# A change to a kernel

A Trainium2 kernel in raw Bass for eight cores. Each change is traced through the code before it is run; then its result is given, and at the end why.

## The inputs

From the reference program:

~~~python
kernel_name = 'mk_recurrent_d2_jaxref_r8_1193d6'
~~~

The reference program's inputs, by name, type and shape, before any split over the cores:

~~~text
L0_attn_x: float32 [2, 1024, 128]
L0_attn_wq: float32 [128, 128]
L0_attn_wk: float32 [128, 128]
L0_attn_wv: float32 [128, 128]
L0_attn_wo: float32 [128, 128]
L0_ffn_w_gate: float32 [352, 128]
L0_ffn_w_up: float32 [352, 128]
L0_ffn_w_down: float32 [128, 352]
L1_attn_w_qkvb: float32 [3088, 128]
L1_attn_w_o: float32 [128, 1024]
L1_attn_ln_g: float32 [128]
L1_attn_ln_b: float32 [128]
L1_ffn_Wr: float32 [128, 4]
L1_ffn_br: float32 [4]
L1_ffn_W1: float32 [4, 128, 512]
L1_ffn_b1: float32 [4, 512]
L1_ffn_W2: float32 [4, 512, 128]
L1_ffn_b2: float32 [4, 128]
~~~

## The kernel

This version passes the check below. Parts that the changes do not touch are left out, as marked.

~~~python
import concourse.bass as bass
from concourse import mybir
from contextlib import ExitStack
CORES = 8
P = 128
SEQS, SEQ, D = 2, 1024, 128
BLOCKS = SEQ // P
HALF = SEQ // 2
HB = BLOCKS // 2
CHUNKS = 4
CHUNK_TILES = [[(i, t) for i in (2 * n, 2 * n + 1) for t in range(SEQS)] for n in range(CHUNKS)]
DVE_TILES = (2, 1, 1, 0)
HEADS, DH = 16, 64
HD = HEADS * DH
FF0 = 352
BLK = 16
EXPERTS, FF1, TOPK = 4, 512, 2
# ... lines 18 to 26 stand in the diff
SCALE1 = float(DH) ** -0.5
def recurrent_d2_kernel(nc, x, w_attn0, w_gate_up, w_down, rope, w_qkvb, w_o, rows, w1, b1, w2, b2, out):
    fp32 = mybir.dt.float32
    i32 = mybir.dt.int32
    ALU = mybir.AluOpType
    ACT = mybir.ActivationFunctionType
    X_AX = mybir.AxisListType.X
# ... lines 34 to 36 left out
    with ctx:
        def sb(name, shape, dt=fp32):
            return ctx.enter_context(nc.sbuf_tensor(name, shape, dt))
        def pb(name, shape):
            return ctx.enter_context(nc.psum_tensor(name, shape, fp32))
        def sem(name):
            return ctx.enter_context(nc.semaphore(name))
        X = sb("X", [P, BLOCKS, SEQS, D])
        XN_ROPE = sb("XN_ROPE", [P, 4 * SEQ])
        XNT = sb("XNT", [P, SEQS, BLOCKS, P])
        KCS = sb("KCS", [P, 2, SEQS, SEQ])
        PRT = sb("PRT", [P, 2, SEQS, SEQ])
        XN = XN_ROPE[:, 0:2 * SEQ].rearrange("p (i t d) -> p i t d", i=BLOCKS, t=SEQS)
        ROPE = XN_ROPE[:, 2 * SEQ:4 * SEQ].rearrange("p (m s) -> p m s", m=2)
        KC, KS = KCS[:, 0, :, :], KCS[:, 1, :, :]
        PR, PT = PRT[:, 0, :, :], PRT[:, 1, :, :]
        WA = sb("WA", [P, 6, D])
        WVO = sb("WVO", [P, D])
        WGU_ALL = sb("WGU", [P, 2 * 3 * D])
        WGU = WGU_ALL[:, :].rearrange("p (n c k) -> p n c k", n=2, c=3)
        WD = sb("WD", [P, FF0])
        WGUT = sb("WGUT", [P, 2, FF0])
        WDT = sb("WDT", [P, 3, D])
        WB = sb("WB", [P, NB])
        W1 = sb("W1", [P, EXPERTS * FF1])
        WO = sb("WO", [P, HD // P, D])
        ROWS = sb("ROWS", [P, 2 * D + EXPERTS])
        B1 = sb("B1", [P, NF])
        W2 = sb("W2", [P, NF, D])
        B2 = sb("B2", [EXPERTS, D])
        gwT = sb("gwT", [EXPERTS, SEQS, P])
        ident = sb("ident", [P, P])
        lower = sb("lower", [P, EXPERTS, EXPERTS])
# ... lines 70 to 76 left out
        QP = sb("QP", [P, 2, 2, SEQS, P])
        QR = sb("QR", [P, 2, SEQS, P])
        KRAW = sb("KRAW", [P, 2, SEQS, 2 * P])
# ... lines 80 to 99 left out
        x1 = sb("x1", [P, SEQS, D])
# ... lines 101 to 105 left out
        x1T = sb("x1T", [P, SEQS, P])
        sm = sb("sm", [P, SEQS, SMALL])
        tb = sb("tb", [P, SEQS, HEADS])
        sig = sb("sig", [P, SEQS, HEADS])
        lg = sb("lg", [P, SEQS, EXPERTS])
        lmax = sb("lmax", [P, SEQS])
        ls = sb("ls", [P, SEQS, EXPERTS])
        lexp = sb("lexp", [P, SEQS, EXPERTS])
        gt = sb("gt", [P, SEQS, EXPERTS, EXPERTS])
        eq = sb("eq", [P, SEQS, EXPERTS, EXPERTS])
        rank = sb("rank", [P, SEQS, EXPERTS])
        wsel = sb("wsel", [P, SEQS, EXPERTS])
        wsum = sb("wsum", [P, SEQS])
        gw = sb("gw", [P, SEQS, EXPERTS])
# ... lines 120 to 126 stand in the diff
        dots = sb("dots", [P, 4, HEADS])
        nd = sb("nd", [P, 4, HEADS])
        zz = sb("zz", [P, 3, HEADS])
        rz = sb("rz", [P, 3, HEADS])
        cc = sb("cc", [P, 10, HEADS])
        V0 = sb("V0", [P, HD])
        OX = sb("OX", [P, HD])
        OV = WB[:, 0:2 * HD].rearrange("p (t c) -> p t c", t=SEQS)
        OT = XNT
        hT = sb("hT", [P, 4, SEQS * P])
        HT_SLOTS = [hT[:, k, :] for k in range(4)] + [KRAW[:, k // 2, k % 2, :] for k in range(4)]
        mo = sb("mo", [P, 2, SEQS, D])
        tm = sb("tm", [P, SEQS, D])
        gm = sb("gm", [P, SEQS, D])
        gscale, gbias = QP[:, 1, 0, :, :], QP[:, 1, 1, :, :]
        y1 = sb("y1", [P, SEQS, D])
        st2 = sb("st2", [P, SEQS, 6])
        mv2 = sb("mv2", [P, SEQS, 2])
# ... lines 145 to 147 left out
        R0 = pb("R0", [P, 1024])
        R1 = pb("R1", [P, 1024])
        HH = pb("HH", [P, 1024])
        YY = pb("YY", [P, 1024])
        XT_SLOTS = (R0[:, 0:512], R0[:, 512:1024], R1[:, 0:512], R1[:, 512:1024])
        K_SLOTS = (HH[:, 512:1024], YY[:, 0:512], R0[:, 0:512], R0[:, 512:1024])
        S_SLOTS = (R1, HH)
# ... lines 155 to 164 stand in the diff
        wb_in, w1_in, b1_in, w2_in = sem("wb_in"), sem("w1_in"), sem("b1_in"), sem("w2_in")
        wo_in, b2_in, rows_in = sem("wo_in"), sem("b2_in"), sem("rows_in")
        ident_zeroed, const_ready = sem("ident_zeroed"), sem("const_ready")
        dve_step = sem("dve_step")
        var_ready, rstd_ready, nmr_ready = sem("var_ready"), sem("rstd_ready"), sem("nmr_ready")
        xn_dve, xn_act = sem("xn_dve"), sem("xn_act")
        xnT_done, xnT_ready = sem("xnT_done"), sem("xnT_ready")
        wvo_done, wvo_ready = sem("wvo_done"), sem("wvo_ready")
        q_done, q_prod, qr_ready = sem("q_done"), sem("q_prod"), sem("qr_ready")
        k_done, k_copied, kc_ready, ks_ready = sem("k_done"), sem("k_copied"), sem("kc_ready"), sem("ks_ready")
        xq_ready, xqT_done, xqT_copied = sem("xq_ready"), sem("xqT_done"), sem("xqT_copied")
        wgate_quant, wguT_done, wguT_copied = sem("wgate_quant"), sem("wguT_done"), sem("wguT_copied")
        wup_inv, wup_mult, wup_exp, wup_step, wup_quant = (sem(f"wup_{n}") for n in ("inv", "mult", "exp", "step", "quant"))
        wd_inv, wd_mult, wd_exp, wd_quant = sem("wd_inv"), sem("wd_mult"), sem("wd_exp"), sem("wd_quant")
        wd_step = sem("wd_step")
        wdT_done, wdT_copied = sem("wdT_done"), sem("wdT_copied")
        scores_done, nmax_ready, p_ready = sem("scores_done"), sem("nmax_ready"), sem("p_ready")
        pT_done, pT_copied = sem("pT_done"), sem("pT_copied")
        at_done, at_copied, s_done = sem("at_done"), sem("at_copied"), sem("s_done")
        gu_done, gate_tanh, h_read, hq_ready = sem("gu_done"), sem("gate_tanh"), sem("h_read"), sem("hq_ready")
# ... lines 185 to 201 stand in the diff
        def by_head(ap):
            return ap.rearrange("p (h d) -> p h d", d=DH)
        def by_seq(ap):
            return ap.rearrange("p (t k) -> p t k", t=SEQS)
        def flat(ap):
            return ap.rearrange("p t d -> p (t d)")
        @block.sync
        def _(sp):
# ... lines 210 to 214 left out
            sp.dma_start(WB[:, :], w_qkvb).then_inc(wb_in, 16)
            sp.dma_start(W1[:, :].rearrange("p (e f) -> p e f", e=EXPERTS), w1.rearrange("e d f -> d e f")).then_inc(w1_in, 16)
            sp.dma_start(ROWS[:, :], rows).then_inc(rows_in, 16)
            sp.dma_start(B1[:, :], b1).then_inc(b1_in, 16)
            sp.dma_start(B2[:, :], b2).then_inc(b2_in, 16)
# ... lines 220 to 226 left out
        def _(pool):
            gp = nc.gpsimd
# ... lines 229 to 237 left out
            def chunk_rstd(n):
                cols = slice(4 * n, 4 * n + 4)
# ... lines 240 to 248 left out
            def fp4_rounded(w, q, b, exp_ready, step, done):
# ... lines 250 to 252 left out
                gp.tensor_tensor(w, w, e, ALU.add).then_inc(step, 1)
                pool.wait_ge(step, 1)
                gp.tensor_tensor(w, w, e, ALU.subtract).then_inc(step, 1)
                pool.wait_ge(step, 2)
                gp.tensor_tensor(blocked, blocked, q[1][:, b].unsqueeze(2).broadcast_to([P, b.stop - b.start, BLK]),
                                 ALU.mult).then_inc(done, 1)
            up, bu, bd = WGU_ALL[:, 3 * D:6 * D], slice(3 * D // BLK, 6 * D // BLK), slice(0, FF0 // BLK)
            pool.wait_ge(q_prod, 1)
            gp.tensor_tensor(QR[:, 0, :, :], QP[:, 0, 0, :, :], QP[:, 0, 1, :, :], ALU.add).then_inc(qr_ready, 1)
            pool.wait_ge(q_prod, 3)
            gp.tensor_tensor(QR[:, 1, :, :], QP[:, 1, 0, :, :], QP[:, 1, 1, :, :], ALU.subtract).then_inc(qr_ready, 1)
            def sine(n):
                cols = slice(2 * n * P, 2 * n * P + 2 * P)
                pool.wait_ge(k_copied, n + 1)
                pool.wait_ge(rope_in[0], 16)
                gp.tensor_tensor(KS[:, :, cols], KRAW[:, n, :, :], ROPE[:, 1, cols].unsqueeze(1).broadcast_to([P, SEQS, 2 * P]),
# ... lines 269 to 271 left out
            sine(1)
            fp4_rounded(up, q_w, bu, wup_exp, wup_step, wup_quant)
            fp4_scaled(WD[:, :], q_d, bd, wd_inv, wd_mult)
            fp4_rounded(WD[:, :], q_d, bd, wd_exp, wd_step, wd_quant)
            for t in range(SEQS):
                pool.wait_ge(var1_ready, t + 1)
                gp.tensor_tensor(rstd1[:, t:t + 1], ve1[:, t:t + 1], minus_half[:, 0:1], ALU.pow).then_inc(rstd1_ready, 1)
# ... lines 279 to 312 stand in the diff
            for n in (1, 3):
                act.dma_start(X[:, 2 * n:2 * n + 2, :, :], x[:, 2 * n:2 * n + 2, :, :]).then_inc(x_in[n], 16)
            act.dma_start(WA[:, :, :], w_attn0).then_inc(wa_in, 16)
            act.dma_start(ROPE[:, :, HALF:SEQ], rope[:, :, HALF:SEQ]).then_inc(rope_in[1], 16)
            act.wait_ge(const_ready, 1)
            sc.activation(table[:, :], minus_half[:, 0:1], ACT.Exp)
            def normalise(n):
                act.wait_ge(nmr_ready, n + 1)
                for i, t in CHUNK_TILES[n][DVE_TILES[n]:]:
                    col = 2 * i + t
                    sc.activation(XN[:, i, t, :], X[:, i, t, :], ACT.Identity, bias=nmr[:, col:col + 1],
                                  scale=rstd[:, col:col + 1]).then_inc(xn_act, 1)
            def copy_xnT(n):
                act.wait_ge(xnT_done, n + 1)
                sc.activation(XNT[:, :, 2 * n:2 * n + 2, :], XT_SLOTS[n].rearrange("p (t i k) -> p t i k", t=SEQS, i=2),
                              ACT.Copy).then_inc(xnT_ready, 1)
            def copy_keys(n):
                act.wait_ge(k_done, n + 1)
                sc.activation(KRAW[:, n, :, :], by_seq(K_SLOTS[n]), ACT.Copy).then_inc(k_copied, 1)
# ... lines 332 to 351 left out
            def exp_scores(t, h):
                act.wait_ge(nmax_ready, t + 1)
                sc.activation(PR[:, t, h * HALF:h * HALF + HALF], S_SLOTS[t][:, h * 512:h * 512 + 512], ACT.Exp,
                              bias=nmax[:, t:t + 1], scale=SCALE0, accum_out=rsum[:, t, h:h + 1]).then_inc(p_ready, 1)
# ... lines 356 to 358 left out
            def copy_at(t):
                act.wait_ge(at_done, t + 1)
                sc.activation(AT[:, t, :], S_SLOTS[t][:, 0:P], ACT.Copy).then_inc(at_copied, 1)
            def copy_pT1(t):
                act.wait_ge(pT_done, 2 * t + 2)
                sc.activation(PT[:, t, HALF:SEQ], S_SLOTS[t][:, 512:1024], ACT.Copy).then_inc(pT_copied, 1)
            gate(0)
            gate(1)
            def copy_hidden(t):
                act.wait_ge(hqT_done, t + 1)
                sc.activation(hqT[:, 0:2, t, :], HQ_SLOTS[t][:, 0:2 * P].rearrange("p (c k) -> p c k", c=2), ACT.Copy).then_inc(hqT_copied, 1)
                sc.activation(hqT[0:96, 2, t, :], HQ_SLOTS[t][0:96, 2 * P:3 * P], ACT.Copy).then_inc(hqT_copied, 1)
            def tanh_down(t):
                act.wait_ge(down_done, t + 1)
                sc.activation(td[:, t, :], YY[:, t * 512:t * 512 + D], ACT.Tanh, scale=0.5).then_inc(down_tanh, 1)
            def copy_x1T(t):
                act.wait_ge(x1T_done, t + 1)
                sc.activation(x1T[:, t, :], X1T_SLOTS[t], ACT.Copy).then_inc(x1T_ready, 1)
# ... lines 377 to 380 left out
            act.wait_ge(wdT_done, 1)
            sc.activation(WDT[:, 0:2, :].rearrange("p c d -> p (c d)"), YY[:, D:3 * D], ACT.Copy).then_inc(wdT_copied, 1)
            sc.activation(WDT[0:96, 2, :], YY[0:96, 3 * D:4 * D], ACT.Copy).then_inc(wdT_copied, 1)
            exp_scores(1, 0)
            exp_scores(1, 1)
            copy_at(0)
            copy_hidden(0)
# ... lines 388 to 396 stand in the diff
                sc.activation(EX[:, n, :], QK_SLOTS[n][:, :], ACT.Relu, scale=-1.0).then_inc(qk_relu, 1)
# ... lines 398 to 442 stand in the diff
        def _(dve):
            v = nc.vector
            steps = [0]
            def mark(ins):
                steps[0] += 1
                ins.then_inc(dve_step, 1)
                return steps[0]
            def need(step):
                dve.wait_ge(dve_step, step)
            def link(ins):
                need(mark(ins))
# ... lines 454 to 457 left out
            def statistics(n):
                dve.wait_ge(x_in[n], 16)
                for col in range(4 * n, 4 * n + 4):
                    last = one_statistic(col)
                return mark(last)
            def moments(n, step):
                need(step)
                for col in range(4 * n, 4 * n + 4):
                    last = v.bn_aggr(mv[:, col, :], st[:, col, :])
                link(last)
                v.tensor_scalar(ve[:, 4 * n:4 * n + 4], mv[:, 4 * n:4 * n + 4, 1], EPS, None, ALU.add).then_inc(var_ready, 1)
            def normalise(n):
                dve.wait_ge(rstd_ready, n + 1)
                cols = slice(4 * n, 4 * n + 4)
# ... lines 472 to 509 left out
            s2 = mark(one_statistic(11))
# ... lines 511 to 521 left out
            s3 = mark(one_statistic(15))
# ... lines 523 to 545 left out
            kg = mark(block_max(q_w, gate, bg))
# ... lines 547 to 549 left out
            kg = mark(block_scale(q_w, bg))
# ... lines 551 to 563 left out
            kg = mark(block_inverse(q_w, bg))
# ... lines 565 to 567 left out
            kg = mark(times(q_w, 3, gate, gate, bg))
# ... lines 569 to 574 left out
            kg = mark(magic(q_w, eg))
            dve.wait_ge(wd_in, 16)
            bw = slice(0, FF0 // BLK)
            kd = mark(block_max(q_d, WD[:, :], bw))
            need(kg)
            kg = mark(round_up(q_w, gate, eg))
            need(kd)
            kd = mark(block_scale(q_d, bw))
            need(kg)
            kg = mark(round_off(q_w, gate, eg))
# ... lines 585 to 599 left out
            kd = mark(exponent(q_d, WD[:, :], slice(0, FF0)))
# ... lines 601 to 611 left out
            def half_scales(t):
                ins = v.tensor_scalar(q_h[2][:, b[t]], q_h[0][:, b[t]], 1.0 / 6.0, 2e-12, ALU.mult, ALU.max)
                step = mark(ins)
# ... lines 615 to 683 left out
            kr = mark(v.tensor_tensor(rall[:, 1:2], rsum[:, 1, 0:1], rsum[:, 1, 1:2], ALU.add))
# ... lines 685 to 688 left out
            kr = mark(v.reciprocal(rinv[:, 1:2], rall[:, 1:2]))
# ... lines 690 to 692 left out
            residual(1)
            variance(1)
            normalise1(1)
            def features(n):
                dve.wait_ge(qk_exp, n + 1)
                v.scalar_tensor_tensor(F[:, n, :], QK_SLOTS[n][:, :], 0.0, EX[:, n, :], ALU.max, ALU.add).then_inc(feat_ready, 1)
# ... lines 699 to 719 stand in the diff
                                 ROWS[:, 2 * D:].unsqueeze(1).broadcast_to([P, SEQS, EXPERTS]), ALU.add))
            link(v.tensor_reduce(lmax[:, :], lg[:, :, :], axis=X_AX, op=ALU.max))
            v.tensor_tensor(ls[:, :, :], lg[:, :, :], lmax[:, :].unsqueeze(2).broadcast_to([P, SEQS, EXPERTS]),
                            ALU.subtract).then_inc(logits_ready, 1)
            full = [P, SEQS, EXPERTS, EXPERTS]
            other = lg[:, :, :].unsqueeze(2).broadcast_to(full)
            theirs = lg[:, :, :].unsqueeze(3).broadcast_to(full)
# ... lines 727 to 833 stand in the diff
            def statistic2(t):
                return mark(v.bn_stats(st2[:, t, :], y1[:, t, :]))
            def moments2(t):
                return mark(v.bn_aggr(mv2[:, t, :], st2[:, t, :]))
            def variance2(t):
                v.tensor_scalar(ve2[:, t:t + 1], mv2[:, t, 1:2], EPS, None, ALU.add).then_inc(var2_ready, 1)
            def centred(t):
                return mark(v.scalar_tensor_tensor(yn[:, t, :], y1[:, t, :], mv2[:, t, 0:1], gscale[:, t, :], ALU.subtract, ALU.mult))
# ... lines 842 to 874 stand in the diff
            tr = nc.tensor.transpose
            pe.wait_ge(const_ready, 3)
            for _ in range(22):
                tr(YY[:, 512:512 + P], ident[:, :], ident[:, :])
            def transpose_xn(n):
                for tile in range(4):
# ... lines 881 to 886 left out
                    last = tr(XT_SLOTS[n][:, (2 * t + i) * P:(2 * t + i + 1) * P], XN[:, 2 * n + i, t, :], ident[:, :])
                last.then_inc(xnT_done, 1)
            def keys(n):
                pe.wait_ge(xnT_ready, n + 1)
                mm(K_SLOTS[n], WA[:, 2, :], XNT[:, :, 2 * n:2 * n + 2, :], start=True, stop=True).then_inc(k_done, 1)
# ... lines 892 to 894 left out
            for m in range(2):
                last = mm(HH[:, m * 256:m * 256 + 256], WA[:, m, :], XNT[:, :, 0, :], start=True, stop=True)
            last.then_inc(q_done, 1)
# ... lines 898 to 907 left out
            for t in range(SEQS):
                last = tr(YY[:, 512 + t * P:512 + (t + 1) * P], xq[:, t * P:(t + 1) * P], ident[:, :])
            last.then_inc(xqT_done, 1)
            def scores(h, t):
# ... lines 912 to 915 left out
                cols = slice(h * HALF, h * HALF + HALF)
                mm(S_SLOTS[t][:, h * 512:h * 512 + 512], QR[:, 0, t, :], KC[:, t, cols], start=True, stop=False)
                mm(S_SLOTS[t][:, h * 512:h * 512 + 512], QR[:, 1, t, :], KS[:, t, cols], start=False, stop=True).then_inc(scores_done, 1)
            def transpose_gate_up(n):
                pe.wait_ge((wgate_quant, wup_quant)[n], 1)
                for c in range(3):
                    w = min(P, FF0 - c * P)
                    last = tr(YY[:, n * 512 + c * P:n * 512 + c * P + w], WGU[0:w, n, c, :], ident[0:w, 0:w])
                last.then_inc(wguT_done, 1)
            def gate_up(t):
                for n in range(2):
                    last = mm(GU_SLOTS[t][:, n * 512:n * 512 + FF0], xqT[:, t, :], WGUT[:, n, :], start=True, stop=True)
# ... lines 928 to 938 left out
            def transpose_p(t, h):
                pe.wait_ge(p_ready, 2 * t + h + 1)
                for i in range(HB):
                    last = tr(S_SLOTS[t][:, h * 512 + i * P:h * 512 + (i + 1) * P],
                              PR[:, t, h * HALF + i * P:h * HALF + (i + 1) * P], ident[:, :])
                last.then_inc(pT_done, 1)
            def attend(t):
                for i in range(BLOCKS):
                    if i % HB == 0:
                        pe.wait_ge(pT_copied, 2 * t + i // HB + 1)
                    last = mm(S_SLOTS[t][:, 0:P], XN[:, i, t, :], PT[:, t, i * P:(i + 1) * P], start=i == 0, stop=i == BLOCKS - 1)
                last.then_inc(at_done, 1)
            def attention_out(t):
                pe.wait_ge(at_copied, t + 1)
                mm(S_SLOTS[t][:, P:2 * P], AT[:, t, :], WVO[:, :], start=True, stop=True).then_inc(s_done, 1)
            def transpose_hidden(t):
                pe.wait_ge(hq_ready, t + 1)
                for n in range(3):
                    w = min(P, FF0 - n * P)
                    last = tr(HQ_SLOTS[t][0:w, n * P:(n + 1) * P], sg[:, t, n * P:n * P + w], ident[:, :])
                last.then_inc(hqT_done, 1)
            def down(t):
                pe.wait_ge(hqT_copied, 2 * t + 2)
                for n in range(3):
                    w = min(P, FF0 - n * P)
                    last = mm(YY[:, t * 512:t * 512 + D], hqT[0:w, n, t, :], WDT[0:w, n, :], start=n == 0, stop=n == 2)
                last.then_inc(down_done, 1)
            def transpose_x1n(t):
                pe.wait_ge(x1n_ready, t + 1)
                tr(X1T_SLOTS[t], x1n[:, t, :], ident[:, :]).then_inc(x1T_done, 1)
            def transpose_w_down():
                pe.wait_ge(wd_quant, 1)
                pe.wait_ge(h_read, 1)
                for c in range(3):
                    w = min(P, FF0 - c * P)
                    last = tr(YY[0:w, (c + 1) * D:(c + 2) * D], WD[:, c * P:c * P + w], ident[:, :])
                last.then_inc(wdT_done, 1)
            def project(t, col, R, m):
                return mm(R[:, m * 512:m * 512 + 512], x1T[:, t, :], WB[:, col + m * 512:col + m * 512 + 512], start=True, stop=True)
            transpose_p(0, 0)
            transpose_p(0, 1)
            transpose_w_down()
            attend(0)
            transpose_hidden(0)
            transpose_p(1, 0)
            transpose_p(1, 1)
            attention_out(0)
# ... lines 986 to 1026 stand in the diff
                    last = mm(y, HT_SLOTS[f % 8][:, t * P:(t + 1) * P], W2[:, f, :], start=f == ex * FT, stop=f == (ex + 1) * FT - 1)
                if quarter == 3:
                    last.then_inc(mlp2_done, 1)
            def moe(f0, f1):
                for f in range(f0, f1):
                    if f < NF:
                        mlp1(f)
                    if f > FT:
                        mlp2((f - FT - 1) // FT, (f - FT - 1) % FT)
            def transpose_heads(t):
                for n in range(HD // P):
                    if t == 0:
# ... lines 1039 to 1045 stand in the diff
                pe.wait_ge(oT_copied, 2 * t + 2)
                for n in range(HD // P):
# ... lines 1048 to 1081 stand in the diff
    import concourse.bacc as bacc
    from concourse.bass_utils import run_bass_kernel_spmd
    g = {k: np.asarray(a) for k, a in inputs.items()}
    swap = np.arange(D).reshape(-1, 2)[:, ::-1].reshape(-1)
    wq, wk, wv, wo = (g["L0_attn_" + n] for n in ("wq", "wk", "wv", "wo"))
    heads = g["L1_attn_w_qkvb"].reshape(HEADS, 3 * DH + 1, D)
    parts = [heads[:, n * DH:(n + 1) * DH].reshape(HD, D).T for n in range(3)] + [heads[:, 3 * DH].T, g["L1_ffn_Wr"]]
# ... lines 1089 to 1094 left out
    rope = np.stack([np.repeat(cos, 2, axis=1).T, np.stack([-sin, sin], axis=-1).reshape(SEQ, D).T], axis=1)
    shared = {
        "w_attn0": np.stack([wq.T, wq[swap].T, wk.T, wk[swap].T, wv, wo.T], axis=1),
        "w_gate_up": gate_up.reshape(2, 3, P, D).transpose(2, 0, 1, 3), "w_down": g["L0_ffn_w_down"],
        "w_qkvb": np.concatenate(parts, axis=1),
        "w_o": g["L1_attn_w_o"].T.reshape(HD // P, P, D).transpose(1, 0, 2),
        "rows": np.broadcast_to(np.concatenate([g["L1_attn_ln_g"], g["L1_attn_ln_b"], g["L1_ffn_br"]]), (P, 2 * D + EXPERTS)),
        "w1": g["L1_ffn_W1"], "b1": g["L1_ffn_b1"].reshape(NF, P).T, "w2": g["L1_ffn_W2"], "b2": g["L1_ffn_b2"],
# ... lines 1103 to 1105 left out
    for core in range(CORES):
# ... lines 1107 to 1117 left out
~~~

## The check

Each version is built for the chip and then run in the instruction-level simulator with its race detector on. The run must end, and the outputs must be finite and agree with the reference within bounds. A version can fail by a data race, a semaphore race, a deadlock, NaN or inf, wrong values, a read of memory that it has not written, or a refusal by the build. The simulator fills memory that was never written with NaN and refuses most reads of bytes that still belong to an earlier tile. The race detector takes semaphore waits and drains, with what follows from them, as order. Queue order serves between TensorE's matmuls and transposes, except in the row-tile case below; on another engine it does not order a compute instruction's write after an earlier compute instruction's read, whatever the distance. It also counts as data races, when nothing orders them, two engines on one PSUM bank and 32-partition quadrant, reads included; two matmuls from different row tiles of one tiling mode into one bank and quadrant; and two Pool instructions in which different Q7 cores both read or both write the same 16 partitions, the cores being counted from each operand's start partition. A wait on an engine's compute instruction covers its earlier compute instructions. Most reads of SBUF or PSUM bytes last written under another tensor's name are refused, padding included.

## Change 1, to the kernel above

~~~diff
--- before.py
+++ after.py
@@ -18,9 +18,7 @@
 FT = FF1 // P
 NF = EXPERTS * FT
 SMALL = HEADS + EXPERTS
-HEADS_AT = 13
-POOL_HEADS = 10
-BIAS_AT = 7
+BIAS_AT = 14
 NB = 3 * HD + SMALL
 EPS = 1e-5
 SCALE0 = float(D) ** -0.5
@@ -120,7 +118,6 @@
         EX = XN_ROPE[:, :].rearrange("p (n c) -> p n c", n=4)
         F = KCS[:, :, :, :].rearrange("p m t s -> p (m t) s")
         PD = PRT[:, :, :, :].rearrange("p m t s -> p (m t) s")
-        FH = sb("FH", [P, 2, HD // 2])
         fs = sb("fs", [P, 4, HEADS])
         rs = sb("rs", [P, 4, HEADS])
         rr = sb("rr", [P, 4, HEADS])
@@ -155,10 +152,11 @@
         HQ_SLOTS = (YY[:, 512:1024], R0[:, 512:1024])
         GU_SLOTS = (YY, R0)
         QK_SLOTS = (R1, R0, HH, YY)
-        X1T_SLOTS = (R0[:, 0:P], HH[:, 512:512 + P])
-        V_SLOTS = (R1, HH)
-        H = [R0[:, 0:512], R0[:, 512:1024]]
-        Y = (YY[:, 0:256], YY[:, 256:512], YY[:, 512:768], R0[:, 0:256])
+        X1T_SLOTS = (R0[:, 0:P], YY[:, 1024 - P:1024])
+        V0_SLOTS = (YY[:, 0:512], HH[:, 512:1024])
+        SM = R0[:, 768:768 + SEQS * SMALL]
+        H = [R0[:, k * 256:(k + 1) * 256] for k in range(4)]
+        Y = [YY[:, k * 256:(k + 1) * 256] for k in range(EXPERTS)]
         x_in = [sem(f"x_in{n}") for n in range(CHUNKS)]
         wgu_in, wd_in, wa_in = sem("wgu_in"), sem("wd_in"), sem("wa_in")
         rope_in = [sem(f"rope_in{h}") for h in range(2)]
@@ -185,17 +183,16 @@
         hqT_done, hqT_copied, down_done, down_tanh = sem("hqT_done"), sem("hqT_copied"), sem("down_done"), sem("down_tanh")
         x1_ready, var1_ready, rstd1_ready, x1n_ready = sem("x1_ready"), sem("var1_ready"), sem("rstd1_ready"), sem("x1n_ready")
         x1T_done, x1T_ready = sem("x1T_done"), sem("x1T_ready")
-        small_done, small_copied, beta_tanh, beta_ready = sem("small_done"), sem("small_copied"), sem("beta_tanh"), sem("beta_ready")
+        small_done, small_copied, beta_tanh = sem("small_done"), sem("small_copied"), sem("beta_tanh")
         logits_ready, lexp_ready, gates_ready = sem("logits_ready"), sem("lexp_ready"), sem("gates_ready")
         qk_done, qk_relu, qk_exp, feat_ready = sem("qk_done"), sem("qk_relu"), sem("qk_exp"), sem("feat_ready")
-        prod_ready, prod_halved, feat_halved = sem("prod_ready"), sem("prod_halved"), sem("feat_halved")
+        prod_ready = sem("prod_ready")
         v_done, v0_copied, coef_ready = sem("v_done"), sem("v0_copied"), sem("coef_ready")
-        o0_ready, ox_ready, o1_part, o1_ready = sem("o0_ready"), sem("ox_ready"), sem("o1_part"), sem("o1_ready")
+        o0_ready, v1_read, o1_ready = sem("o0_ready"), sem("v1_read"), sem("o1_ready")
         oT_done, oT_copied, wo_done = sem("oT_done"), sem("oT_copied"), sem("wo_done")
         mlp1_done, hT_ready, mlp2_done = sem("mlp1_done"), sem("hT_ready"), sem("mlp2_done")
         gwT_done, gwT_copied, bias_done, bias_copied = sem("gwT_done"), sem("gwT_copied"), sem("bias_done"), sem("bias_copied")
         moe_summed, moe_tanh = sem("moe_summed"), sem("moe_tanh")
-        gate_ready, gbias_part, gbias_ready = sem("gate_ready"), sem("gbias_part"), sem("gbias_ready")
         var2_ready, rstd2_ready = sem("var2_ready"), sem("rstd2_ready")
         out_ready, out_sent = sem("out_ready"), sem("out_sent")
         block = ctx.enter_context(nc.Block())
@@ -279,34 +276,15 @@
             def product(n, f0, f1):
                 pool.wait_ge(feat_ready, max(f0, f1) + 1)
                 gp.tensor_tensor(PD[:, n, :], F[:, f0, :], F[:, f1, :], ALU.mult).then_inc(prod_ready, 1)
-            def halve(n):
-                pool.wait_ge(prod_ready, n + 1)
-                p = by_head(PD[:, n, :])
-                gp.tensor_tensor(p[:, :, 0:DH // 2], p[:, :, 0:DH // 2], p[:, :, DH // 2:DH], ALU.add).then_inc(prod_halved, 1)
-            def halve_features(n):
-                pool.wait_ge(feat_ready, n + 1)
-                f = by_head(F[:, n, :])
-                gp.tensor_tensor(FH[:, n - 2, :].rearrange("p (h d) -> p h d", d=DH // 2), f[:, :, 0:DH // 2], f[:, :, DH // 2:DH],
-                                 ALU.add).then_inc(feat_halved, 1)
             product(0, 0, 1)
-            halve(0)
-            halve_features(2)
-            halve_features(3)
             product(1, 1, 2)
-            halve(1)
-            pool.wait_ge(v0_copied, 1)
-            pool.wait_ge(coef_ready, 1)
-            gp.tensor_tensor(by_head(OX[:, :])[:, 0:POOL_HEADS, :], by_head(V0[:, :])[:, 0:POOL_HEADS, :],
-                             cc[:, 2, 0:POOL_HEADS].unsqueeze(2).broadcast_to([P, POOL_HEADS, DH]), ALU.mult).then_inc(ox_ready, 1)
+            product(3, 1, 3)
+            product(2, 2, 3)
             def rstd_out(t):
                 pool.wait_ge(var2_ready, t + 1)
                 gp.tensor_tensor(rstd2[:, t:t + 1], ve2[:, t:t + 1], minus_half[:, 0:1], ALU.pow).then_inc(rstd2_ready, 1)
-            rstd_out(0)
-            pool.wait_ge(gate_ready, 1)
-            gp.tensor_tensor(gbias[:, :, :], gm[:, :, :], ROWS[:, D:2 * D].unsqueeze(1).broadcast_to([P, SEQS, D]), ALU.mult).then_inc(gbias_part, 1)
-            pool.wait_ge(gbias_part, 1)
-            gp.tensor_tensor(gbias[:, :, :], gbias[:, :, :], x1[:, :, :], ALU.add).then_inc(gbias_ready, 1)
-            rstd_out(1)
+            for t in range(SEQS):
+                rstd_out(t)
         @block.scalar
         def _(act):
             sc = nc.scalar
@@ -388,9 +366,9 @@
             copy_pT(1)
             tanh_down(0)
             copy_pT1(1)
+            copy_at(1)
             copy_x1T(0)
             copy_hidden(1)
-            copy_at(1)
             tanh_down(1)
             def relu(n):
                 act.wait_ge(qk_done, n + 1)
@@ -398,45 +376,46 @@
             def exp(n):
                 act.wait_ge(qk_relu, n + 1)
                 sc.activation(EX[:, n, :], EX[:, n, :], ACT.Exp, scale=-1.0).then_inc(qk_exp, 1)
+            def copy_v0(half):
+                act.wait_ge(v_done, 1)
+                sc.activation(V0[:, half * 512:half * 512 + 512], V0_SLOTS[half], ACT.Copy).then_inc(v0_copied, 1)
             relu(0)
             exp(0)
+            relu(1)
             copy_x1T(1)
-            relu(1)
+            copy_v0(1)
             exp(1)
+            copy_v0(0)
             relu(2)
+            exp(2)
             act.wait_ge(small_done, 1)
-            sc.activation(sm[:, :, :].rearrange("p t c -> p (t c)"), YY[:, 512:512 + 2 * SMALL], ACT.Copy).then_inc(small_copied, 1)
+            sc.activation(sm[:, :, :].rearrange("p t c -> p (t c)"), SM, ACT.Copy).then_inc(small_copied, 1)
+            relu(3)
             act.wait_ge(small_copied, 1)
             sc.activation(tb[:, :, :], sm[:, :, 0:HEADS], ACT.Tanh, scale=0.5).then_inc(beta_tanh, 1)
-            exp(2)
-            relu(3)
+            exp(3)
             act.wait_ge(logits_ready, 1)
             sc.activation(lexp[:, :, :], ls[:, :, :], ACT.Exp).then_inc(lexp_ready, 1)
-            exp(3)
             sc.activation(table[:, :], minus_half[:, 0:1], ACT.Gelu)
             act.wait_ge(b1_in, 16)
             def copy_oT(t, half):
                 act.wait_ge(oT_done, 2 * t + half + 1)
                 sc.activation(OT[:, t, 4 * half:4 * half + 4, :].rearrange("p c k -> p (c k)"),
-                              V_SLOTS[t][:, half * 512:half * 512 + 512], ACT.Copy).then_inc(oT_copied, 1)
+                              HH[:, half * 512:half * 512 + 512], ACT.Copy).then_inc(oT_copied, 1)
             for f in range(NF):
                 act.wait_ge(mlp1_done, f + 1)
                 if f >= 8:
                     act.wait_ge(mlp2_done, f // FT - 1)
-                sc.activation(HT_SLOTS[f % 8], H[f % 2][:, 0:2 * P], ACT.Gelu, bias=B1[:, f:f + 1]).then_inc(hT_ready, 1)
-                if f == FT:
-                    act.wait_ge(v_done, 1)
-                    sc.activation(V0[:, :], V_SLOTS[0][:, :], ACT.Copy).then_inc(v0_copied, 1)
+                sc.activation(HT_SLOTS[f % 8], H[f % 4], ACT.Gelu, bias=B1[:, f:f + 1]).then_inc(hT_ready, 1)
+                if f == BIAS_AT - 1:
+                    act.wait_ge(gwT_done, 1)
+                    sc.activation(gwT[:, :, :], by_seq(HH[0:EXPERTS, 0:256]), ACT.Copy).then_inc(gwT_copied, 1)
                 if f == BIAS_AT:
-                    act.wait_ge(gwT_done, 1)
-                    sc.activation(gwT[:, :, :], by_seq(YY[0:EXPERTS, 768:1024]), ACT.Copy).then_inc(gwT_copied, 1)
-                if f == BIAS_AT + 2:
                     act.wait_ge(bias_done, 1)
-                    sc.activation(mo[:, 1, :, :], by_seq(YY[:, 512:768]), ACT.Copy).then_inc(bias_copied, 1)
-                if f in (HEADS_AT, HEADS_AT + 1):
-                    copy_oT(0, f - HEADS_AT)
-            copy_oT(1, 0)
-            copy_oT(1, 1)
+                    sc.activation(mo[:, 1, :, :], by_seq(HH[:, 512:768]), ACT.Copy).then_inc(bias_copied, 1)
+            for t in range(SEQS):
+                for half in range(2):
+                    copy_oT(t, half)
             act.wait_ge(moe_summed, 1)
             sc.activation(tm[:, :, :], mo[:, 1, :, :], ACT.Tanh).then_inc(moe_tanh, 1)
         @block.vector
@@ -699,21 +678,16 @@
             def sum_features(n):
                 dve.wait_ge(feat_ready, n + 1)
                 return mark(v.tensor_reduce(fs[:, n, :], by_head(F[:, n, :]), axis=X_AX, op=ALU.add))
-            def own_product(n, f0, f1):
-                dve.wait_ge(feat_ready, max(f0, f1) + 1)
-                return mark(v.tensor_tensor(PD[:, n, :], F[:, f0, :], F[:, f1, :], ALU.mult))
-            def own_dot(n, step):
-                need(step)
+            def dot(n, k):
+                dve.wait_ge(prod_ready, k)
                 return mark(v.tensor_reduce(dots[:, n, :], by_head(PD[:, n, :]), axis=X_AX, op=ALU.add))
-            def halved_dot(n):
-                dve.wait_ge(prod_halved, n + 1)
-                return mark(v.tensor_reduce(dots[:, n, :], by_head(PD[:, n, :])[:, :, 0:DH // 2], axis=X_AX, op=ALU.add))
-            def weigh(dst, t, coef):
-                return v.tensor_tensor(by_head(dst), by_head(V_SLOTS[t][:, :]),
+            def weigh(dst, values, coef):
+                return v.tensor_tensor(by_head(dst), by_head(values),
                                        cc[:, coef, :].unsqueeze(2).broadcast_to([P, HEADS, DH]), ALU.mult)
             features(0)
             s0 = sum_features(0)
             features(1)
+            s1 = sum_features(1)
             dve.wait_ge(small_copied, 1)
             dve.wait_ge(rows_in, 16)
             link(v.tensor_tensor(lg[:, :, :], sm[:, :, HEADS:SMALL],
@@ -727,107 +701,90 @@
             dve.wait_ge(const_ready, 6)
             v.tensor_tensor(gt[:, :, :, :], other, theirs, ALU.is_gt)
             link(v.tensor_tensor(eq[:, :, :, :], other, theirs, ALU.is_equal))
-            k = mark(v.tensor_tensor(eq[:, :, :, :], eq[:, :, :, :], lower[:, :, :].unsqueeze(1).broadcast_to(full), ALU.mult))
-            s1 = sum_features(1)
-            need(k)
+            link(v.tensor_tensor(eq[:, :, :, :], eq[:, :, :, :], lower[:, :, :].unsqueeze(1).broadcast_to(full), ALU.mult))
             k = mark(v.tensor_tensor(gt[:, :, :, :], gt[:, :, :, :], eq[:, :, :, :], ALU.add))
             features(2)
+            need(k)
+            k = mark(v.tensor_reduce(rank[:, :, :], gt[:, :, :, :], axis=X_AX, op=ALU.add))
+            s2 = sum_features(2)
+            features(3)
+            s3 = sum_features(3)
+            need(s3)
+            ks = mark(v.reciprocal(rs[:, :, :], fs[:, :, :]))
+            d0 = dot(0, 1)
+            d1 = dot(1, 2)
+            d3 = dot(3, 3)
             dve.wait_ge(beta_tanh, 1)
-            v.tensor_scalar(sig[:, :, :], tb[:, :, :], 0.5, 0.5, ALU.mult, ALU.add).then_inc(beta_ready, 1)
-            need(k)
-            k = mark(v.tensor_reduce(rank[:, :, :], gt[:, :, :, :], axis=X_AX, op=ALU.add))
-            need(s1)
-            ks = mark(v.reciprocal(rs[:, 0:2, :], fs[:, 0:2, :]))
+            kb = mark(v.tensor_scalar(sig[:, :, :], tb[:, :, :], 0.5, 0.5, ALU.mult, ALU.add))
+            need(ks)
+            v.tensor_tensor(rr[:, 1:3, :], rs[:, 1:3, :], rs[:, 2:4, :], ALU.mult)
+            v.tensor_tensor(rr[:, 0, :], rs[:, 0, :], rs[:, 1, :], ALU.mult)
+            ks = mark(v.tensor_tensor(rr[:, 3, :], rs[:, 1, :], rs[:, 3, :], ALU.mult))
             dve.wait_ge(lexp_ready, 1)
             need(k)
             k = mark(v.scalar_tensor_tensor(wsel[:, :, :], rank[:, :, :], float(TOPK), lexp[:, :, :], ALU.is_lt, ALU.mult))
             need(ks)
-            ks = mark(v.tensor_tensor(rr[:, 0, :], rs[:, 0, :], rs[:, 1, :], ALU.mult))
-            features(3)
+            ks = mark(v.tensor_tensor(nd[:, 0:2, :], dots[:, 0:2, :], rr[:, 0:2, :], ALU.mult))
             need(k)
             k = mark(v.tensor_reduce(wsum[:, :], wsel[:, :, :], axis=X_AX, op=ALU.add))
-            p2 = own_product(2, 2, 3)
+            need(ks)
+            ks = mark(v.tensor_scalar(zz[:, 0, :], nd[:, 0, :], EPS, None, ALU.add))
             need(k)
             k = mark(v.reciprocal(wsum[:, :], wsum[:, :]))
-            d0 = halved_dot(0)
-            need(d0)
-            d0 = mark(v.tensor_tensor(nd[:, 0, :], dots[:, 0, :], rr[:, 0, :], ALU.mult))
+            need(ks)
+            ks = mark(v.reciprocal(rz[:, 0, :], zz[:, 0, :]))
             need(k)
             v.scalar_tensor_tensor(gw[:, :, :], wsel[:, :, :], 0.5, wsum[:, :].unsqueeze(2).broadcast_to([P, SEQS, EXPERTS]),
                                    ALU.mult, ALU.mult).then_inc(gates_ready, 1)
-            need(d0)
-            d0 = mark(v.tensor_scalar(zz[:, 0, :], nd[:, 0, :], EPS, None, ALU.add))
-            p3 = own_product(3, 1, 3)
-            need(d0)
-            d0 = mark(v.reciprocal(rz[:, 0, :], zz[:, 0, :]))
-            d2 = own_dot(2, p2)
-            need(d0)
-            dve.wait_ge(beta_ready, 1)
-            d0 = mark(v.scalar_tensor_tensor(cc[:, 9, :], sig[:, 0, :], SCALE1 / (1 + EPS), rz[:, 0, :], ALU.mult, ALU.mult))
-            dve.wait_ge(feat_halved, 2)
-            k = mark(v.tensor_reduce(fs[:, 2:4, :], FH[:, :, :].rearrange("p n (h d) -> p n h d", d=DH // 2), axis=X_AX, op=ALU.add))
-            need(d0)
-            d0 = mark(v.tensor_tensor(cc[:, 0, :], cc[:, 9, :], nd[:, 0, :], ALU.mult))
-            need(k)
-            k = mark(v.reciprocal(rs[:, 2:4, :], fs[:, 2:4, :]))
-            d3 = own_dot(3, p3)
-            need(k)
-            v.tensor_tensor(rr[:, 1:3, :], rs[:, 1:3, :], rs[:, 2:4, :], ALU.mult)
-            k = mark(v.tensor_tensor(rr[:, 3, :], rs[:, 1, :], rs[:, 3, :], ALU.mult))
-            need(d0)
-            dve.wait_ge(v0_copied, 1)
-            weigh(OV[:, 0, :], 0, 0).then_inc(o0_ready, 1)
-            need(k)
+            need(ks)
+            link(v.scalar_tensor_tensor(cc[:, 9, :], sig[:, 0, :], SCALE1 / (1 + EPS), rz[:, 0, :], ALU.mult, ALU.mult))
+            d2 = dot(2, 4)
+            ks = mark(v.tensor_tensor(cc[:, 0, :], cc[:, 9, :], nd[:, 0, :], ALU.mult))
             need(d2)
-            need(d3)
             k = mark(v.tensor_tensor(nd[:, 2:4, :], dots[:, 2:4, :], rr[:, 2:4, :], ALU.mult))
-            d1 = halved_dot(1)
-            need(k)
+            need(ks)
+            dve.wait_ge(v0_copied, 2)
+            weigh(OV[:, 0, :], V0[:, :], 0).then_inc(o0_ready, 1)
+            need(k)
+            k = mark(v.tensor_scalar(zz[:, 1, :], nd[:, 3, :], EPS, None, ALU.add))
+            d1 = mark(v.scalar_tensor_tensor(zz[:, 2, :], nd[:, 1, :], EPS, nd[:, 2, :], ALU.add, ALU.add))
             v.tensor_tensor(cc[:, 4, :], sig[:, 1, :], nd[:, 2, :], ALU.mult)
-            k = mark(v.tensor_scalar(zz[:, 1, :], nd[:, 3, :], EPS, None, ALU.add))
             need(d1)
-            d1 = mark(v.tensor_tensor(nd[:, 1, :], dots[:, 1, :], rr[:, 1, :], ALU.mult))
-            need(k)
-            k = mark(v.reciprocal(rz[:, 1, :], zz[:, 1, :]))
-            need(d1)
-            d1 = mark(v.scalar_tensor_tensor(zz[:, 2, :], nd[:, 1, :], EPS, nd[:, 2, :], ALU.add, ALU.add))
+            k = mark(v.reciprocal(rz[:, 1:3, :], zz[:, 1:3, :]))
             need(k)
             k = mark(v.tensor_tensor(cc[:, 3, :], nd[:, 3, :], rz[:, 1, :], ALU.mult))
-            need(d1)
-            d1 = mark(v.reciprocal(rz[:, 2, :], zz[:, 2, :]))
+            v.scalar_tensor_tensor(cc[:, 8, :], sig[:, 0, :], SCALE1 / (1 + EPS), rz[:, 2, :], ALU.mult, ALU.mult)
             need(k)
             k = mark(v.tensor_tensor(cc[:, 5, :], cc[:, 4, :], cc[:, 3, :], ALU.mult))
-            need(d1)
-            v.scalar_tensor_tensor(cc[:, 8, :], sig[:, 0, :], SCALE1 / (1 + EPS), rz[:, 2, :], ALU.mult, ALU.mult)
-            need(k)
+            need(k)
+            d1 = mark(v.scalar_tensor_tensor(cc[:, 1, :], cc[:, 5, :], SCALE1, rz[:, 2, :], ALU.mult, ALU.mult))
             k = mark(v.tensor_tensor(cc[:, 6, :], cc[:, 5, :], cc[:, 3, :], ALU.mult))
-            d1 = mark(v.scalar_tensor_tensor(cc[:, 1, :], cc[:, 5, :], SCALE1, rz[:, 2, :], ALU.mult, ALU.mult))
-            need(k)
-            link(v.tensor_tensor(cc[:, 7, :], nd[:, 1, :], cc[:, 6, :], ALU.subtract))
-            v.tensor_tensor(cc[:, 2, :], cc[:, 7, :], cc[:, 8, :], ALU.mult).then_inc(coef_ready, 1)
             need(d1)
             dve.wait_ge(v_done, 2)
-            weigh(OV[:, 1, :], 1, 1).then_inc(o1_part, 1)
-            dve.wait_ge(coef_ready, 1)
-            k = mark(v.tensor_tensor(by_head(OX[:, :])[:, POOL_HEADS:, :], by_head(V0[:, :])[:, POOL_HEADS:, :],
-                                     cc[:, 2, POOL_HEADS:].unsqueeze(2).broadcast_to([P, HEADS - POOL_HEADS, DH]), ALU.mult))
-            dve.wait_ge(o1_part, 1)
-            dve.wait_ge(ox_ready, 1)
-            v.tensor_tensor(OV[:, 1, 0:512], OV[:, 1, 0:512], OX[:, 0:512], ALU.add).then_inc(o1_ready, 1)
-            need(k)
-            v.tensor_tensor(OV[:, 1, 512:HD], OV[:, 1, 512:HD], OX[:, 512:HD], ALU.add).then_inc(o1_ready, 1)
+            weigh(OV[:, 1, :], R1[:, :], 1).then_inc(v1_read, 1)
+            need(k)
+            link(v.tensor_tensor(cc[:, 7, :], nd[:, 1, :], cc[:, 6, :], ALU.subtract))
+            link(v.tensor_tensor(cc[:, 2, :], cc[:, 7, :], cc[:, 8, :], ALU.mult))
+            k = mark(weigh(OX[:, :], V0[:, :], 2))
+            need(k)
+            dve.wait_ge(v1_read, 1)
+            for half in range(2):
+                cols = slice(half * 512, half * 512 + 512)
+                v.tensor_tensor(OV[:, 1, cols], OV[:, 1, cols], OX[:, cols], ALU.add).then_inc(o1_ready, 1)
             def weigh_expert(ex):
                 for t in range(SEQS):
                     y = Y[ex][:, t * D:(t + 1) * D]
                     ins = v.scalar_tensor_tensor(mo[:, ex % 2, t, :], y, gw[:, t, ex:ex + 1], mo[:, (ex + 1) % 2, t, :],
                                                  ALU.mult, ALU.add)
                 return ins
-            dve.wait_ge(mlp2_done, EXPERTS // 2)
             dve.wait_ge(gates_ready, 1)
             dve.wait_ge(bias_copied, 1)
-            k = mark(weigh_expert(0))
-            need(k)
-            k = mark(weigh_expert(1))
+            for ex in range(EXPERTS):
+                dve.wait_ge(mlp2_done, ex + 1)
+                if ex < EXPERTS - 1:
+                    link(weigh_expert(ex))
+                else:
+                    weigh_expert(ex).then_inc(moe_summed, 1)
             def attended(t):
                 dve.wait_ge(wo_done, t + 1)
                 return mark(v.tensor_tensor(y1[:, t, :], R1[:, t * 512:t * 512 + D], x1n[:, t, :], ALU.add))
@@ -842,33 +799,22 @@
             def result(t):
                 dve.wait_ge(rstd2_ready, t + 1)
                 v.scalar_tensor_tensor(OUT[:, t, :], yn[:, t, :], rstd2[:, t:t + 1], gbias[:, t, :], ALU.mult, ALU.add).then_inc(out_ready, 1)
-            need(attended(0))
-            need(statistic2(0))
-            need(moments2(0))
-            variance2(0)
-            dve.wait_ge(mlp2_done, EXPERTS - 1)
-            need(k)
-            k = mark(weigh_expert(2))
-            dve.wait_ge(mlp2_done, EXPERTS)
-            need(k)
-            weigh_expert(3).then_inc(moe_summed, 1)
             dve.wait_ge(moe_tanh, 1)
-            v.scalar_tensor_tensor(gm[:, :, :], tm[:, :, :], 1.0, mo[:, 1, :, :], ALU.add, ALU.mult).then_inc(gate_ready, 1)
-            dve.wait_ge(gate_ready, 1)
-            kg = mark(v.tensor_tensor(gscale[:, :, :], gm[:, :, :], ROWS[:, 0:D].unsqueeze(1).broadcast_to([P, SEQS, D]), ALU.mult))
-            need(attended(1))
-            ka = statistic2(1)
+            link(v.scalar_tensor_tensor(gm[:, :, :], tm[:, :, :], 1.0, mo[:, 1, :, :], ALU.add, ALU.mult))
+            v.tensor_tensor(gscale[:, :, :], gm[:, :, :], ROWS[:, 0:D].unsqueeze(1).broadcast_to([P, SEQS, D]), ALU.mult)
+            kg = mark(v.tensor_tensor(gbias[:, :, :], gm[:, :, :], ROWS[:, D:2 * D].unsqueeze(1).broadcast_to([P, SEQS, D]), ALU.mult))
             need(kg)
-            kc = centred(0)
-            need(ka)
-            link(v.bn_aggr(mv2[:, 1, :], st2[:, 1, :]))
-            variance2(1)
-            kd = centred(1)
-            dve.wait_ge(gbias_ready, 1)
-            need(kc)
-            result(0)
-            need(kd)
-            result(1)
+            kg = mark(v.tensor_tensor(gbias[:, :, :], gbias[:, :, :], x1[:, :, :], ALU.add))
+            for t in range(SEQS):
+                need(attended(t))
+                need(statistic2(t))
+                need(moments2(t))
+                variance2(t)
+                if t == 0:
+                    need(kg)
+                kc = centred(t)
+                need(kc)
+                result(t)
         @block.tensor
         def _(pe):
             mm = nc.tensor.matmul
@@ -986,41 +932,40 @@
             pe.wait_ge(wdT_copied, 2)
             down(0)
             attend(1)
+            attention_out(1)
             transpose_x1n(0)
             transpose_hidden(1)
             pe.wait_ge(wb_in, 16)
             pe.wait_ge(x1T_ready, 1)
             project(0, 0, QK_SLOTS[0], 0)
             down(1)
-            attention_out(1)
             project(0, 0, QK_SLOTS[0], 1).then_inc(qk_done, 1)
             project(0, HD, QK_SLOTS[1], 0)
             project(0, HD, QK_SLOTS[1], 1).then_inc(qk_done, 1)
+            def values0(half):
+                return mm(V0_SLOTS[half], x1T[:, 0, :], WB[:, 2 * HD + half * 512:2 * HD + half * 512 + 512], start=True, stop=True)
+            values0(0)
             transpose_x1n(1)
+            values0(1).then_inc(v_done, 1)
             pe.wait_ge(x1T_ready, 2)
             project(1, 0, QK_SLOTS[2], 0)
+            pe.wait_ge(v0_copied, 1)
             project(1, 0, QK_SLOTS[2], 1).then_inc(qk_done, 1)
+            pe.wait_ge(v0_copied, 2)
+            project(1, HD, QK_SLOTS[3], 0)
+            project(1, HD, QK_SLOTS[3], 1).then_inc(qk_done, 1)
+            pe.wait_ge(feat_ready, 2)
             for t in range(SEQS):
-                last = mm(YY[:, 512 + t * SMALL:512 + (t + 1) * SMALL], x1T[:, t, :], WB[:, 3 * HD:], start=True, stop=True)
+                last = mm(SM[:, t * SMALL:(t + 1) * SMALL], x1T[:, t, :], WB[:, 3 * HD:], start=True, stop=True)
             last.then_inc(small_done, 1)
-            project(1, HD, QK_SLOTS[3], 0)
-            pe.wait_ge(small_copied, 1)
-            project(1, HD, QK_SLOTS[3], 1).then_inc(qk_done, 1)
-            pe.wait_ge(feat_ready, 1)
-            project(0, 2 * HD, V_SLOTS[0], 0)
-            project(0, 2 * HD, V_SLOTS[0], 1).then_inc(v_done, 1)
             def mlp1(f):
-                if f >= 2:
-                    pe.wait_ge(hT_ready, f - 1)
-                mm(H[f % 2][:, 0:2 * P], W1[:, f * P:(f + 1) * P], x1T[:, :, :].rearrange("p t k -> p (t k)"),
+                if f >= 4:
+                    pe.wait_ge(hT_ready, f - 3)
+                mm(H[f % 4], W1[:, f * P:(f + 1) * P], x1T[:, :, :].rearrange("p t k -> p (t k)"),
                    start=True, stop=True).then_inc(mlp1_done, 1)
             def mlp2(ex, quarter):
                 t, half = quarter // 2, quarter % 2
                 y = Y[ex][:, t * D:(t + 1) * D]
-                if ex == EXPERTS - 1 and quarter == 0:
-                    pe.wait_ge(hT_ready, NF - 1)
-                if ex == 2 and quarter == 0:
-                    pe.wait_ge(bias_copied, 1)
                 first = ex * FT + half * FT // 2
                 for f in range(first, first + FT // 2):
                     pe.wait_ge(hT_ready, f + 1)
@@ -1039,7 +984,7 @@
                         pe.wait_ge(o0_ready, 1)
                     else:
                         pe.wait_ge(o1_ready, n // 4 + 1)
-                    last = tr(V_SLOTS[t][:, n * P:(n + 1) * P], OV[:, t, n * P:(n + 1) * P], ident[:, :])
+                    last = tr(HH[:, n * P:(n + 1) * P], OV[:, t, n * P:(n + 1) * P], ident[:, :])
                     if n % 4 == 3:
                         last.then_inc(oT_done, 1)
             def heads_out(t):
@@ -1048,34 +993,35 @@
                     last = mm(R1[:, t * 512:t * 512 + D], OT[:, t, n, :], WO[:, n, :], start=n == 0, stop=n == HD // P - 1)
                 last.then_inc(wo_done, 1)
             pe.wait_ge(w1_in, 16)
-            pe.wait_ge(feat_ready, 2)
-            moe(0, 2)
-            pe.wait_ge(feat_ready, 3)
-            project(1, 2 * HD, V_SLOTS[1], 0)
-            moe(2, 3)
-            project(1, 2 * HD, V_SLOTS[1], 1).then_inc(v_done, 1)
-            moe(3, FT + 1)
+            moe(0, 3)
+            pe.wait_ge(small_copied, 1)
+            moe(3, 4)
+            for half in range(2):
+                last = project(1, 2 * HD, R1, half)
+            last.then_inc(v_done, 1)
+            moe(4, FT + 1)
             pe.wait_ge(feat_ready, 4)
             pe.wait_ge(w2_in, 16)
             moe(FT + 1, BIAS_AT)
             pe.wait_ge(gates_ready, 1)
             for t in range(SEQS):
-                last = tr(YY[0:EXPERTS, 768 + t * P:768 + (t + 1) * P], gw[:, t, :], ident[:, :])
+                last = tr(HH[0:EXPERTS, t * P:(t + 1) * P], gw[:, t, :], ident[:, :])
             last.then_inc(gwT_done, 1)
-            moe(BIAS_AT, BIAS_AT + 2)
+            moe(BIAS_AT, BIAS_AT + 1)
             pe.wait_ge(gwT_copied, 1)
             pe.wait_ge(b2_in, 16)
             for t in range(SEQS):
-                last = mm(YY[:, 512 + t * D:512 + (t + 1) * D], gwT[:, t, :], B2[:, :], start=True, stop=True)
+                last = mm(HH[:, 512 + t * D:512 + (t + 1) * D], gwT[:, t, :], B2[:, :], start=True, stop=True)
             last.then_inc(bias_done, 1)
-            moe(BIAS_AT + 2, HEADS_AT + 1)
+            moe(BIAS_AT + 1, NF)
+            pe.wait_ge(bias_copied, 1)
             transpose_heads(0)
-            moe(HEADS_AT + 1, HEADS_AT + 4)
+            moe(NF, NF + FT + 1)
+            pe.wait_ge(oT_copied, 2)
+            transpose_heads(1)
             pe.wait_ge(wo_in, 16)
+            pe.wait_ge(v1_read, 1)
             heads_out(0)
-            moe(HEADS_AT + 4, NF + FT - 1)
-            transpose_heads(1)
-            moe(NF + FT - 1, NF + FT + 1)
             heads_out(1)
 def kernel(**inputs):
     import numpy as np
~~~

### Trace

**Step 1. The hunks, in order.**
- Constants: `HEADS_AT` and `POOL_HEADS` go; `BIAS_AT` becomes 14.
- SBUF: `FH` goes.
- PSUM maps: `X1T_SLOTS[1]` moves to `YY[:, 896:1024]`. `V0_SLOTS` is (YY first bank, HH second bank). `SM` is `R0[:, 768:808]`. `H` becomes four 256-column pieces of R0 and `Y` four 256-column pieces of YY.
- Semaphores: `beta_ready`, `prod_halved`, `feat_halved`, `ox_ready`, `o1_part`, `gate_ready`, `gbias_part` and `gbias_ready` go; `v1_read` comes.
- Pool: products only, in order 0, 1, 3, 2, then two `rstd_out`.
- ACT: `copy_at(1)` earlier, `copy_v0` halves, `SM` copy, Gelu from `H[f % 4]`, gwT and bias read from HH, `copy_oT` from HH.
- DVE: dots from Pool products, coefficients reordered, V1 read from R1, experts weighed one at a time.
- PE: `attention_out(1)` earlier, `values0`, `SM` matmuls in R0, V1 in R1, new `moe` splits, transposes into HH.

**Step 2. Bank arithmetic.** A PSUM bank holds 512 fp32 columns per partition, and each of R0, R1, HH and YY is 1024 columns, so two banks. R0a is R0[0:512] and R0b is R0[512:1024], and so on. `H[0]` and `H[1]` lie in R0a; `H[2]`, `H[3]` and `SM` lie in R0b. `Y[0]`, `Y[1]` lie in YYa and `Y[2]`, `Y[3]` in YYb. The removed `H` had its two slots in two different banks.

**Step 3. Removed semaphores.** Does any wait on a deleted name survive in the printed code? The halves, `ox_ready`, `gate_ready` and the `gbias` pair lose both their waits and their increments in the diff. `sig` is now covered by `kb`: later DVE waits through `need` are on marks after it. No wait is stranded.

**Step 4. ACT and PE around x1T.** PE runs `attend(1)`, then `attention_out(1)`, which waits `at_copied` 2. ACT reaches `copy_at(1)` right after `copy_pT1(1)`, which needs only `pT_done` 4. PE has issued both transposes of sequence 1 by then, so no cycle forms.

`values0(0)` writes YYa. Its latest earlier ACT readers are `tanh_down(0)` and the WDT copies. PE has waited `x1T_ready` 1, incremented by `copy_x1T(0)`, later on ACT than those. A wait on an engine's compute instruction covers its earlier compute instructions, so that closes.

`transpose_x1n(1)` writes YYb, where `down(1)` was read by `tanh_down(1)`. It waits `x1n_ready` 2. The body of `residual` is left out, so whether that wait covers the read is not visible here.

**Step 5. V0 and the QK slots.** `values0(1)` carries `v_done` 1 and follows `values0(0)` in PE order. `copy_v0(1)` reads HHb and increments to 1; `copy_v0(0)` reads YYa and increments to 2. PE writes HHa first, then waits `v0_copied` 1 before HHb, and `v0_copied` 2 before YYa. YYb was released by `x1T_ready` 2. All of these are ordered.

**Step 6. Small projection.** PE waits `feat_ready` 2, so `features(1)` has read R0, and `relu(1)` came before it through `qk_exp` 2. The two `SM` matmuls then write R0[768:808] and raise `small_done`. Each is a complete start-and-stop group at disjoint columns, so the shared bank harms no sum. ACT then reads `SM`:
`sc.activation(sm..., SM, ACT.Copy).then_inc(small_copied, 1)`.

**Step 7. First `moe` trips against that copy.** Next on PE:
`moe(0, 3)` and only then `pe.wait_ge(small_copied, 1)`.
For f = 0, 1, 2, `mlp1` has no wait, as `if f >= 4` is false. f = 2 writes `H[2]`, R0[512:768], in R0b. ACT reads R0[768:808] in R0b as soon as `small_done` is 1. Does anything order them? `small_done` comes before both; `small_copied` is waited after f = 2. ACT holds no wait on `mlp1_done` before its copy. The bytes are disjoint, yet a PE write and an ACT read meet on one bank across all four quadrants. The Trainium skill's page on PSUM says two engines on one bank and quadrant collide even at different addresses, and that guarding must be by bank. That is a race under the check's rule.

**Step 8. Steady state of `H`.** Gelu f = 0 waits `mlp1_done` 1 and reads `H[0]` in R0a. PE issues `mlp1(1)` into `H[1]`, also R0a, with no wait on `hT_ready`. Nothing makes Gelu 0 wait for `mlp1_done` 2, so these are unordered.

Middle trip, f = 4: `pe.wait_ge(hT_ready, 1)` releases `H[0]`, while Gelu 1 may still read `H[1]` in R0a. Trip f = 5 waits `hT_ready` 2 and writes R0a; Gelu 4 reads `H[0]` in R0a after `mlp1_done` 5 and is unordered with it. Last pair, f = 15: it waits `hT_ready` 12 and writes `H[3]`; Gelu 14 reads `H[2]` in the same bank and waits `mlp1_done` 15, not 16. The fault repeats throughout.

**Step 9. `Y`.** DVE runs `dve.wait_ge(mlp2_done, ex + 1)` and reads `Y[0]` in YYa after 1. PE goes on to `mlp2(1, 0)` into `Y[1]`, also YYa. No PE wait concerns `weigh_expert(0)`. The removed code waited `mlp2_done` 2 before reading either. This is the same kind of conflict, later.

**Step 10. Could a hang come instead?** ACT at f = 13 waits `gwT_done`; PE reaches it after `moe(5, 14)`, whose `mlp1(13)` needs `hT_ready` 10 and whose `mlp2(2, 0)` needs 10. Both come before ACT's stop. ACT at f = 14 waits `bias_done`; PE needs `gwT_copied`, given at f = 13. ACT at f = 8 and 12 needs `mlp2_done` 1 and 2, raised in PE trips 8 and 12, which need `hT_ready` at most 9 at f = 12 and 5 at f = 8. No cycle shows.

**Step 11. Values.** Products arrive 0, 1, 3, 2, and `dot(0, 1)`, `dot(1, 2)`, `dot(3, 3)`, `dot(2, 4)` match those counts. V1 in R1 follows `feat_ready` 2, so slot 0 is free. `heads_out` waits `v1_read`. No wrong value appears.

**Step 12. Forecast.** Several certain unordered bank pairs stand. The first met is PE's `mlp1(2)` into R0b against ACT's `SM` copy, followed by `mlp1(1)` against Gelu 0 in R0a. They are unordered on every schedule, so the race detector should report a PSUM bank conflict before any output is compared.

Verdict before the run: it fails with a data race (chance of passing: 4 in 100).

### Result

The version failed with a data race.

~~~text
PsumBankConflict: PSUM bank conflict (core 0): Activation READ(R0) and the earlier PE WRITE(R0) both use PSUM bank 1, partitions 0-31, and nothing orders them: the earlier instruction is PE instruction #131 and engine Activation is only synchronized with PE instructions through #128.
Prior Instruction I-882 :  PE Matmult out=[dt.float32@R0_set+512:[[1024, 128], [1, 256]]] in=[dt.float32@x1T_set:[[256, 128], [1, 256]], dt.float32@W1_set+256:[[2048, 128], [1, 128]]] start_tensor_calc=True stop_tensor_calc=True tile_size=(128, 128) tile_position=(0, 0)  update:S[mlp1_done]++1
Current Instruction I-234 : ACT Activation wait:S[small_done]>=1 out=[dt.float32@sm_set:[[40, 128], [1, 40]]] in=[dt.float32@R0_set+768:[[1024, 128], [1, 40]], 0, 1, 0] func=ActivationFunctionType.Copy  update:S[small_copied]++1
~~~

## Trying a fix

Step 7 found this: PE #131 is `mlp1(2)` at R0+512, ACT I-234 the copy at R0+768, known only through PE #128, which raised `small_done`. Guards must work per bank and quadrant; steps 8 and 9 name the same slip in `H` and `Y`, mended too.

~~~diff
--- before.py
+++ after.py
@@ -156,5 +156,5 @@
         V0_SLOTS = (YY[:, 0:512], HH[:, 512:1024])
         SM = R0[:, 768:768 + SEQS * SMALL]
-        H = [R0[:, k * 256:(k + 1) * 256] for k in range(4)]
+        H = [R0[:, k:k + 256] for k in (0, 512, 256, 768)]
         Y = [YY[:, k * 256:(k + 1) * 256] for k in range(EXPERTS)]
         x_in = [sem(f"x_in{n}") for n in range(CHUNKS)]
@@ -781,5 +781,5 @@
             dve.wait_ge(bias_copied, 1)
             for ex in range(EXPERTS):
-                dve.wait_ge(mlp2_done, ex + 1)
+                dve.wait_ge(mlp2_done, ex + 2 - ex % 2)
                 if ex < EXPERTS - 1:
                     link(weigh_expert(ex))
@@ -960,6 +960,6 @@
             last.then_inc(small_done, 1)
             def mlp1(f):
-                if f >= 4:
-                    pe.wait_ge(hT_ready, f - 3)
+                if f >= 2:
+                    pe.wait_ge(hT_ready, f - 1)
                 mm(H[f % 4], W1[:, f * P:(f + 1) * P], x1T[:, :, :].rearrange("p t k -> p (t k)"),
                    start=True, stop=True).then_inc(mlp1_done, 1)
@@ -994,7 +994,7 @@
                 last.then_inc(wo_done, 1)
             pe.wait_ge(w1_in, 16)
-            moe(0, 3)
+            moe(0, 1)
             pe.wait_ge(small_copied, 1)
-            moe(3, 4)
+            moe(1, 4)
             for half in range(2):
                 last = project(1, 2 * HD, R1, half)
~~~

Consecutive f alternate R0's banks, and `mlp1(f)` waits for Gelu f-2, the last reader of its bank. The first write into the second bank follows `small_copied`. DVE reads each YY bank after both its experts finish. The tighter waits could deadlock, but `mlp1(14)` needs `hT_ready` 13 and `mlp1(15)` needs 14, both raised before ACT waits `gwT_done`. A hidden conflict on another bank remains the chief risk. Chance of passing: 88 in 100.

The patched version passed the check.

The pass bears out both the cause and the deadlock count; the patched version was not run on a chip. It cures the fault by real waits. The forecast's "The first write into the second bank follows `small_copied`" holds only for `mlp1`, since the `SM` matmuls write there earlier. PE's four-slot run-ahead and weighing expert 2 beside expert 3 are given up. The `Y` hunk was not tested alone.

## Why change 1 failed

The rule that decides the case is the check's, and the Trainium skill's page on PSUM gives its ground: two engines on one bank and partition quadrant need an order between them, even at different addresses.

Before the change the small result lay in YY's second bank, and PE waited `small_copied` before it wrote that bank again. The two `H` slots lay in different banks, with a wait on `hT_ready` f - 1.

A chip can be harmed: that page has colliding accesses raise an error, with colliding readers mostly getting wrong data. Whether the two overlap in time on a chip is not run.

The trace in hindsight. Step 7 decided it, and step 2's bank arithmetic holds.

Step 9 is false where it has DVE read `Y[0]` after `mlp2_done` 1 while PE goes on to `mlp2(1, 0)`. DVE first waits `bias_copied` 1. The bias matmuls follow `moe(14, 15)`, by which PE has issued `mlp2` through (2, 1), so the writes to `Y[1]` are finished. The open pair is `Y[2]`, read after `mlp2_done` 3, against `mlp2(3, 0)` into `Y[3]`. The patched version closes it by waiting for 4 before experts 2 and 3.

Step 8's Gelu conflicts recount correctly, and the patched version lacks them; no run reported them. Step 4 left the `residual` part open: that body is still not shown, but the patched version keeps those lines and passed.

Step 3 is too broad on `sig`: the first `need(ks)` and `need(k)` after `kb` wait on marks before it. The next `need(ks)`, on the `rr` mark, comes after `kb` and before `sig` is read, so its conclusion holds.

To carry over. When a change splits a PSUM tensor into smaller slots or parks a small result beside them, map each slot to its 512-column fp32 bank, and check that something orders each engine's accesses against every other engine's accesses to the same bank and 32-partition quadrant, reads and writes alike, not just to its own columns. Either side may do the waiting: in the patch PE's `mlp1` writes wait for ACT's reads, while DVE's `Y` reads wait for PE's writes.
